# A change to a kernel

A Trainium2 kernel in raw Bass. Each change is traced through the code before it is run; then its result is given, and at the end why.

## The inputs

From the reference program:

~~~python
kernel_name = 'mk_recurrent_d1_jaxref_r8_f07194'
_drawn_inputs = setup_inputs
def setup_inputs(seed: int=0):
    np.random.seed(seed)
    _w = jnp.asarray
    def _L0_attn_setup():
        import jax, jax.numpy as jnp
        import numpy as np
        key = jax.random.key(seed)
        ks = jax.random.split(key, 5)
        B, S, D = (1, 512, 256)
        H, Dh = (16, 128)
        scale = 1.0 / np.sqrt(D).astype(np.float32)
        return {'x': jax.random.normal(ks[0], (B, S, D), dtype=jnp.float32), 'W_K': jax.random.normal(ks[1], (H, Dh, D), dtype=jnp.float32) * scale, 'W_Q': jax.random.normal(ks[2], (H, Dh, D), dtype=jnp.float32) * scale, 'W_V': jax.random.normal(ks[3], (H, Dh, D), dtype=jnp.float32) * scale, 'W_O': jax.random.normal(ks[4], (D, H * Dh), dtype=jnp.float32) * scale}
    _L0_attn_in = _L0_attn_setup()
    def _L0_ffn_setup():
        import jax, jax.numpy as jnp
        import numpy as np
        B_, S, D = (4, 512, 256)
        OUT = 256
        E, R = (8, 16)
        ALPHA = 32.0
        SCALING = ALPHA / R
        key = jax.random.key(seed)
        ks = jax.random.split(key, 6)
        x = jax.random.normal(ks[0], (B_, S, D), dtype=jnp.float32)
        W_base = jax.random.normal(ks[1], (OUT, D), dtype=jnp.float32) * D ** (-0.5)
        b_base = jax.random.normal(ks[2], (OUT,), dtype=jnp.float32) * 0.01
        router_W = jax.random.normal(ks[3], (E, D), dtype=jnp.float32) * D ** (-0.5)
        A = jax.random.normal(ks[4], (E, R, D), dtype=jnp.float32) * D ** (-0.5)
        Bw = jax.random.normal(ks[5], (E, OUT, R), dtype=jnp.float32) * 0.02
        return {'x': x, 'W_base': W_base, 'b_base': b_base, 'router_W': router_W, 'A': A, 'Bw': Bw}
    _L0_ffn_in = _L0_ffn_setup()
    _d = {'L0_attn_x': _L0_attn_in['x'], 'L0_attn_W_K': _L0_attn_in['W_K'], 'L0_attn_W_Q': _L0_attn_in['W_Q'], 'L0_attn_W_V': _L0_attn_in['W_V'], 'L0_attn_W_O': _L0_attn_in['W_O'], 'L0_ffn_W_base': _L0_ffn_in['W_base'], 'L0_ffn_b_base': _L0_ffn_in['b_base'], 'L0_ffn_router_W': _L0_ffn_in['router_W'], 'L0_ffn_A': _L0_ffn_in['A'], 'L0_ffn_Bw': _L0_ffn_in['Bw']}
    _x0 = _d['L0_attn_x']
    _d['L0_attn_x'] = jax.random.normal(jax.random.fold_in(jax.random.key(seed), 1), (1, 2048, 256), dtype=_x0.dtype)
    del _x0
    return _d
def setup_inputs(seed=0):
    import zlib
    import numpy as np
    out = dict(_drawn_inputs(seed))
    spreads = {}
    factors = {'L0_ffn_b_base': 25.325}
    for name, (base, spread) in spreads.items():
        noise = np.random.default_rng([zlib.crc32(name.encode()), seed]).standard_normal(out[name].shape)
        drawn = base * np.exp(spread * noise) if base else spread * noise
        out[name] = jnp.asarray(drawn.astype(out[name].dtype))
    for name, factor in factors.items():
        out[name] = (out[name] * factor).astype(out[name].dtype)
    return out
~~~

## The kernel

This version passes the check below. Parts that the changes do not touch are left out, as marked.

~~~python
from collections import namedtuple
from contextlib import ExitStack
import concourse.bass as bass
from concourse import mybir
ALU = mybir.AluOpType
ACT = mybir.ActivationFunctionType
AX = mybir.AxisListType.X
F32 = mybir.dt.float32
F32R = mybir.dt.float32r
BF16 = mybir.dt.bfloat16
P = 128
TB = 4
BW = TB * P
LAG = 3
PROBS = LAG + 1
SCORE_BANKS = 3
AUX_BANKS = 3
MASKED = -1.0e10
SCALING = 2.0
EPS = 1e-5
Score = namedtuple("Score", "n head g kt")
Value = namedtuple("Value", "n head g kt")
RowMax = namedtuple("RowMax", "aux head g q c last")
Project = namedtuple("Project", "aux ev which head b")
ProjectV = namedtuple("ProjectV", "aux ev pair b half")
SplitZ = namedtuple("SplitZ", "gi")
Sums = namedtuple("Sums", "aux gi")
Out = namedtuple("Out", "aux gi half")
Normed = namedtuple("Normed", "aux ev c b")
Spread = namedtuple("Spread", "aux head g")
Base = namedtuple("Base", "b")
def number(kinds):
    plan, aux, ev = [], 0, 0
    for kind, args in kinds:
        if kind in (Normed, Project, ProjectV):
            plan.append(kind(aux, ev, *args))
            ev += 1
        elif kind in (RowMax, Spread, Sums, Out):
            plan.append(kind(aux, *args))
        else:
            plan.append(kind(*args))
            continue
        aux += 1
    return plan, aux, ev
def row_maxes(head, g, blocks=None):
    return [(RowMax, (head, g, q, c)) for c in (range(g + 1) if blocks is None else blocks) for q in range(TB)]
def mark_last(kinds):
    left = {}
    for kind, args in kinds:
        if kind is RowMax:
            left[args[:2]] = left.get(args[:2], 0) + 1
    whole = {args[:2] for kind, args in kinds if kind is RowMax and args[3] == args[1]}
    marked = []
    for kind, args in kinds:
        if kind is RowMax:
            left[args[:2]] -= 1
            args += (left[args[:2]] == 0 and args[:2] in whole,)
        marked.append((kind, args))
    return marked
def start_jobs(NB):
    kinds = [(Normed, (c, b)) for b in range(NB) for c in range(2)]
    kinds += [(Project, (w, 0, b)) for b in range(2) for w in "kq"] + [(Project, ("q", 0, 2))]
    return kinds + row_maxes(0, 0) + row_maxes(0, 1) + row_maxes(0, 2, (0, 1))
SCHEDULE = (
    "V11 w | w V01 V00 | w | Pk02 Pq03 V10 v z7 s7 | "
    "v o70 | v o71 | M0212 M0222 v Z0 Pk03 | v M0202 S0 M0232 | M0330 M0320 v | M0332 v M0310 B02 | M0311 O00 v M0322 "
    "| v M0302 | "
    "M0312 O01 v M0300 | v | M0323 Pq10 v Z1 Pq11 V21 M0303 | v | M0313 v S1 | M0333 v | v M0331 Pk10 | M0321 v "
    "M0301 | V20 O10 M1010 v | v M1000 M1030 | v M1020 O11 M1100 | v B03 | "
    "M1110 v | v | v M1130 Z2 V30 V31 Pk11 | v | v | M1111 M1121 v Pq12 | v S2 | M1210 M1220 v O20 | v | "
    "M1211 v | v M1101 | v M1200 M1120 | v | M1231 v O21 M1131 | v | M1201 v M1221 M1230 | "
    "v | v | v Z3 | v S3 Pk12 | "
    "O30 v | Pq13 O31 v | M1232 v M1222 Z4 | Pk13 M1212 v | S4 M1300 v M1202 | M1332 M1322 O40 v M1310 | v "
    "M1302 M1312 O41 | v M1321 B12 | "
    "v M1330 | M1303 v | M1323 v Pq20 Z5 Pq21 Pk20 | v S5 M1331 | v | M1311 v M1301 O50 | v | M2010 v M1320 | "
    "v M1333 M1313 | v | M2100 O51 M2020 v | v B13 M2120 | "
    "v M2000 | v | v M2130 M2110 Pk21 Z6 | v S6 | v | M2121 v M2030 | Pq22 O60 v | v | M2131 M2200 v O61 | v "
    "| v | M2111 v M2101 | v M2211 | v | M2221 v | M2201 v M2230 M2220 M2210 M2231 "
)
AFTER_LAST = "w w w z7 s7 o70 o71"
def plan_program(PAIRS, NB):
# ... lines 82 to 85 left out
    kinds, values = start_jobs(NB), iter(range(len(steps)))
    def follow(codes, i):
        for code in codes.split():
            what, digits = code[0], tuple(int(digit) for digit in code[1:] if digit.isdigit())
            if what in "wzso" and i == 0:
                continue
            if what in "vw":
                m = next(values)
                kinds.append((Value, (m, *steps[m])))
            elif what in "ZSOzso":
                gi = (i if what.isupper() else i - 1) * groups + digits[0]
                kinds.append(({"Z": SplitZ, "S": Sums, "O": Out}[what.upper()], (gi, *digits[1:])))
            elif what == "V":
                kinds.append((ProjectV, (i, *digits)))
            elif 2 * i + digits[0] < 2 * PAIRS:
                head = 2 * i + digits[0]
                which = (code[1], head) if what == "P" else (head,)
                kinds.append(({"P": Project, "M": RowMax, "B": Spread}[what], (*which, *digits[1:])))
    for n, step in enumerate(steps):
        kinds.append((Score, (n, *step)))
        follow(listed[n % tiles], n // tiles)
    follow(AFTER_LAST, PAIRS)
    assert next(values, None) is None
    kinds.insert(kinds.index((Sums, (groups * PAIRS - 1,))), (Base, (0,)))
    return number(mark_last(kinds))
def on_vector(score):
    return score.g >= 2 and score.kt < TB * score.g and score.kt % 6 > 0
def attention_layer(nc, x, wqk, wv, wo, ffn_w, lora_b, bias, out):
    S, D = x.shape[1], x.shape[2]
    DC = D // P
    NT, NB = S // P, S // BW
    H = wqk.shape[1]
    PAIRS = H // 2
    E = 8
    R = lora_b.shape[0] // E
    FW = D + E + E * R
    SCALE = float(P) ** -0.5
    assert DC == 2 and NT == TB * NB and H % 2 == 0 and E * R == P
    plan, AUX_JOBS, _ = plan_program(PAIRS, NB)
    TILES = 2 * TB * NB * (NB + 1) // 2
    GROUPS = 2 * NB
    with ExitStack() as ctx:
        def sb(name, shape, dt=F32):
            return ctx.enter_context(nc.sbuf_tensor(name, shape, dt))
        def sem(name):
            return ctx.enter_context(nc.semaphore(name))
        xT_hi, xT_lo = (sb(f"xT_{s}", [P, DC, S], F32R) for s in ("hi", "lo"))
        kT_hi, kT_lo = (sb(f"kT_{s}", [P, 6, BW], F32R) for s in ("hi", "lo"))
        qT_hi, qT_lo = (sb(f"qT_{s}", [P, NB, BW], F32R) for s in ("hi", "lo"))
        v_hi, v_lo = (sb(f"v_{s}", [P, NT, 2 * P], F32R) for s in ("hi", "lo"))
        probs = sb("probs", [P, PROBS, BW])
        p_hi, p_lo = (sb(f"p_{s}", [P, PROBS, BW], F32R) for s in ("hi", "lo"))
        z_hi, z_lo = (sb(f"z_{s}", [P, BW], F32R) for s in ("hi", "lo"))
        colsum = sb("colsum", [P, 2, BW])
        shift = sb("shift", [P, NB, TB, P], F32R)
        partmax = sb("partmax", [P, NB, TB, NB])
        rowmax = sb("rowmax", [P, NB, TB])
        negmax = sb("negmax", [P, 2, BW])
        rinv = sb("rinv", [P, 2, TB])
        acc = sb("acc", [P, NT, D])
        wraw = sb("wraw", [P, 3, BW])
        wqk_hi, wqk_lo = (sb(f"wqk_{s}", [P, 2, 2, DC, P], F32R) for s in ("hi", "lo"))
        wv_hi, wv_lo = (sb(f"wv_{s}", [P, DC, 2 * P], F32R) for s in ("hi", "lo"))
        wo_hi, wo_lo = (sb(f"wo_{s}", [P, 2, D], F32R) for s in ("hi", "lo"))
        ident = sb("ident", [P, P])
        neg_ident = sb("neg_ident", [P, P])
        ident_bf = sb("ident_bf", [P, P], BF16)
        mask_bf = sb("mask_bf", [P, P], BF16)
        mask_rows = sb("mask_rows", [P, BW])
        zeros = sb("zeros", [P, P])
        wait_slot = sb("wait_slot", [P, AUX_BANKS])
        ones = sb("ones", [P, P])
        ones_r = sb("ones_r", [P, P], F32R)
# ... lines 159 to 169 left out
        ps = ctx.enter_context(nc.psum_tensor("ps", [P, 8, BW], F32))
        st = [ps[:, k, :] for k in range(SCORE_BANKS)]
        zb = [ps[:, SCORE_BANKS + k, :] for k in range(2)]
        aux = [ps[:, SCORE_BANKS + 2 + k, :] for k in range(AUX_BANKS)]
        x_in = [sem(f"x_in{b}") for b in range(NB)]
        wqk_in, wv_in, wo_in = sem("wqk_in"), sem("wv_in"), sem("wo_in")
        weight_hi = sem("weight_hi")
        wqk_ready, wv_ready, wo_ready = sem("wqk_ready"), sem("wv_ready"), sem("wo_ready")
        consts = sem("consts")
        made = sem("made")
# ... lines 180 to 184 left out
        aux_full = sem("aux_full")
        aux_hi = sem("aux_hi")
        aux_free = sem("aux_free")
        max_ready = sem("max_ready")
        shift_ready = sem("shift_ready")
        scores_ready = sem("scores_ready")
        shifted = sem("shifted")
        probs_ready = sem("probs_ready")
        hi_ready = sem("hi_ready")
        lo_ready = sem("lo_ready")
# ... lines 195 to 197 left out
        ffn_in = sem("ffn_in")
# ... lines 199 to 209 left out
        stored = sem("stored")
        def k_slot(head, b):
            return NB + b if head % 2 and b < 2 else b
        shifts_before = [0]
        for job in plan:
            if isinstance(job, Score):
                shifts_before.append(shifts_before[-1] + on_vector(job))
        SLOTS = 2
        def tiles_out(job):
            return job.gi * TB + 2 * job.half
        def columns(t):
            return P * (t.kt % TB) if t.kt // TB == t.g else 0
        def tiles_until(gi):
            return gi // GROUPS * TILES + sum(TB * (k % NB + 1) for k in range(gi % GROUPS + 1))
        def mm3(dst, w_hi, w_lo, m_hi, m_lo, first=True, last=True):
            nc.tensor.matmul(dst, w_hi, m_hi, start=first, stop=False)
            nc.tensor.matmul(dst, w_hi, m_lo, start=False, stop=False)
            return nc.tensor.matmul(dst, w_lo, m_hi, start=False, stop=last)
        def ffn_banks(b):
            return ps[:, TB * (b % 2):TB * (b % 2 + 1), :]
        def routed_T(b):
            return ffn_banks(b + 1)[:, TB - 1, :].rearrange("p (t n) -> p t n", t=TB)
        def f32(ap):
            return ap.bitcast(F32)
        def evacuated(job):
            src = aux[job.aux % AUX_BANKS]
            if isinstance(job, Normed):
                cols = slice(job.b * BW, (job.b + 1) * BW)
                return src, xT_hi[:, job.c, cols], xT_lo[:, job.c, cols]
            if isinstance(job, ProjectV):
                t = TB * job.b + 2 * job.half
                return (src.rearrange("p (t n) -> p t n", t=2), v_hi[:, t:t + 2, :], v_lo[:, t:t + 2, :])
            hi, lo = (qT_hi, qT_lo) if job.which == "q" else (kT_hi, kT_lo)
            slot = job.b if job.which == "q" else k_slot(job.head, job.b)
            return src, hi[:, slot, :], lo[:, slot, :]
        block = ctx.enter_context(nc.Block())
        @block.sync
        def _(sp):
            xt = x[0].rearrange("(b t p) d -> b p t d", p=P, t=TB)
            for b in range(NB):
                sp.dma_start(acc[:, TB * b:TB * (b + 1), :], xt[b]).then_inc(x_in[b], 16)
                if b == 0:
                    sp.dma_start(wraw[:, 0, :], wqk[:, 0, :]).then_inc(wqk_in, 16)
                    sp.dma_start(wraw[:, 1, :], wv[:, 0, :]).then_inc(wv_in, 16)
                    sp.dma_start(wraw[:, 2, :], wo[:, 0, :]).then_inc(wo_in, 16)
            def loads(i, last):
                sp.wait_ge(wqk_ready, 2 * i + 1)
                sp.dma_start(wraw[:, 0, :], wqk[:, 2 * i + 1, :] if last else
                             wqk[:, 2 * i + 1, :]).then_inc(wqk_in, 16)
                if last:
                    return
                for raw, src, ready, arrived in ((1, wv, wv_ready, wv_in), (2, wo, wo_ready, wo_in)):
                    sp.wait_ge(ready, i + 1)
                    sp.dma_start(wraw[:, raw, :], src[:, i + 1, :])\
                      .then_inc(arrived, 16)
                sp.wait_ge(wqk_ready, 2 * i + 2)
                sp.dma_start(wraw[:, 0, :], wqk[:, 2 * i + 2, :])\
                  .then_inc(wqk_in, 16)
            for i in range(PAIRS - 1):
                loads(i, False)
            loads(PAIRS - 1, True)
            sp.wait_ge(wqk_ready, H)
            sp.wait_ge(wv_ready, PAIRS)
            sp.wait_ge(wo_ready, PAIRS)
            for c in range(DC):
                sp.dma_start(wraw[:, c, 0:FW], ffn_w[:, c, :]).then_inc(ffn_in, 16)
            sp.dma_start(wraw[:, 2, 0:D], lora_b).then_inc(ffn_in, 16)
            sp.dma_start(wraw[:, 2, D:2 * D], bias.partition_broadcast(P)).then_inc(ffn_in, 16)
            out_t = out[0].rearrange("(b t p) d -> b p t d", p=P, t=TB)
            sp.wait_ge(lo_ready, PAIRS * TILES)
            sp.wait_ge(sum_done, PAIRS * TILES)
            for b in range(NB):
                k = b % 2
                if b >= 2:
                    sp.wait_ge(result, b - 1)
                sp.dma_start(probs[:, 2 * k:2 * k + 2, :].rearrange("p a (t d) -> p (a t) d", d=D), xt[b])\
                  .then_inc(x_again[k], 16)
                if b:
                    sp.wait_ge(result, b)
                    sp.dma_start(out_t[b - 1], acc[:, TB * (b - 1):TB * b, :]).then_inc(stored, 16)
            sp.wait_ge(result, NB)
            sp.dma_start(out_t[NB - 1], acc[:, TB * (NB - 1):, :]).then_inc(stored, 16)
            sp.wait_ge(stored, 16 * NB)
        @block.gpsimd
        def _(pool):
            def split_weights(raw, hi, lo, arrived, count, nth, ready):
                pool.wait_ge(arrived, count)
                nc.gpsimd.tensor_tensor(hi, raw, zeros[:, 0:1].broadcast_to([P, raw.shape[-1]]), ALU.add)\
                  .then_inc(weight_hi, 1)
                pool.wait_ge(weight_hi, nth)
                nc.gpsimd.tensor_tensor(lo, raw, f32(hi), ALU.subtract).then_inc(ready, 1)
            def flat(t):
                return t.rearrange("p a b -> p (a b)") if len(t.shape) == 3 else t.rearrange("p a b c -> p (a b c)")
            nc.gpsimd.memset(ident[:, :], 0.0).then_inc(made, 1)
            nc.gpsimd.memset(neg_ident[:, :], 0.0).then_inc(made, 1)
            nc.gpsimd.memset(ident_bf[:, :], 0.0).then_inc(made, 1)
            nc.gpsimd.memset(mask_bf[:, :], 0.0).then_inc(made, 1)
            nc.gpsimd.memset(mask_rows[:, :], 0.0).then_inc(made, 1)
            nc.gpsimd.memset(zeros[:, :], 0.0)
            nc.gpsimd.memset(ones[:, :], 1.0).then_inc(made, 1)
            for e in range(E):
                nc.gpsimd.memset(rank[:, :, e:e + 1], float(E - e))
            pool.wait_ge(made, 6)
            diagonal = dict(compare_op=ALU.not_equal, base=0, pattern=[[-1, P]], channel_multiplier=1)
            nc.gpsimd.affine_select(out=ident[:, :], in_=ident[:, :], fill=1.0, **diagonal)
            nc.gpsimd.affine_select(out=neg_ident[:, :], in_=neg_ident[:, :], fill=-1.0, **diagonal)
            nc.gpsimd.affine_select(out=ident_bf[:, :], in_=ident_bf[:, :], fill=1.0, **diagonal)
            nc.gpsimd.affine_select(out=mask_bf[:, :], in_=mask_bf[:, :], compare_op=ALU.is_ge, fill=MASKED,
                                    base=0, pattern=[[1, P]], channel_multiplier=-1)
            nc.gpsimd.affine_select(out=mask_rows[:, BW - P:], in_=mask_rows[:, BW - P:], compare_op=ALU.is_ge,
                                    fill=MASKED, base=0, pattern=[[-1, P]], channel_multiplier=1)
            nc.gpsimd.tensor_copy(ones_r[:, :], ones[:, :]).then_inc(consts, 1)
            split_weights(wraw[:, 0, :], flat(wqk_hi[:, 0]), flat(wqk_lo[:, 0]), wqk_in, 16, 1, wqk_ready)
            split_weights(wraw[:, 1, :], flat(wv_hi[:, :, :]), flat(wv_lo[:, :, :]), wv_in, 16, 2, wv_ready)
            def make_shift(job, block_no):
                pool.wait_ge(max_ready, block_no)
                k = job.g
                nc.gpsimd.tensor_tensor(
                    shift[:, k, :, :], neg_ident[:, None, :].broadcast_to([P, TB, P]),
                    rowmax[:, k, :][:, :, None].broadcast_to([P, TB, P]), ALU.mult).then_inc(shift_ready, 1)
            normed_jobs = sum(isinstance(job, Normed) for job in plan)
            pool.wait_ge(aux_full, normed_jobs)
            nc.gpsimd.memset(acc[:, :, :], 0.0).then_inc(out_added, SLOTS)
            blocks, his = 0, 2
            for job in plan:
                if isinstance(job, RowMax) and job.last:
                    blocks += 1
                    make_shift(job, blocks)
                elif isinstance(job, Out):
                    for k in range(2):
                        pool.wait_ge(out_scaled, tiles_out(job) + k + 1)
                        dst = acc[:, TB * (job.gi % NB) + 2 * job.half + k, :]
                        nc.gpsimd.tensor_tensor(dst, dst, scaled[:, k, :], ALU.add).then_inc(out_added, 1)
                if not isinstance(job, Score):
                    continue
                n, c0 = job.n, columns(job)
                gi = job.head * NB + job.g
                total, tile = colsum[:, gi % 2, :], probs[:, n % PROBS, :]
                pool.wait_ge(probs_ready, n + 1)
                if job.kt == 0:
                    if job.g == 0:
# ... lines 351 to 386 left out
        def _(act):
            act.wait_ge(moments_done, 1)
            nc.scalar.activation(rstd[:, 1, :], rstd[:, 0, :], ACT.Sqrt).then_inc(sqrt_done, 1)
            sums_aux = {job.gi: job.aux for job in plan if isinstance(job, Sums)}
            for job in plan:
                if isinstance(job, (Normed, Project, ProjectV)):
                    src, hi, _ = evacuated(job)
                    act.wait_ge(aux_full, job.aux + 1)
                    nc.scalar.activation(hi, src, ACT.Copy).then_inc(aux_hi, 1)
                elif isinstance(job, Score):
                    n, c0 = job.n, columns(job)
                    k = n % PROBS
                    if on_vector(job):
                        act.wait_ge(shifted, shifts_before[n] + 1)
                    else:
                        act.wait_ge(scores_ready, n + 1)
                    if n >= PROBS:
                        act.wait_ge(sum_done, n - PROBS + 1)
                    src = st[n % SCORE_BANKS][:, c0:]
                    nc.scalar.activation(probs[:, k, c0:], src, ACT.Exp, scale=SCALE).then_inc(probs_ready, 1)
                    nc.scalar.activation(p_hi[:, k, c0:], src, ACT.Exp, scale=SCALE).then_inc(hi_ready, 1)
                elif isinstance(job, Out):
                    act.wait_ge(aux_full, job.aux + 1)
                    if job.half == 0:
                        act.wait_ge(aux_free, sums_aux[job.gi] + 1)
                    for k in range(2):
                        act.wait_ge(out_added, tiles_out(job) + k + 1)
                        q = 2 * job.half + k
                        nc.scalar.activation(scaled[:, k, :], aux[job.aux % AUX_BANKS][:, k * D:(k + 1) * D],
                                             ACT.Copy, scale=rinv[:, job.gi % 2, q:q + 1])\
                          .then_inc(out_scaled, 1)
                elif isinstance(job, SplitZ):
                    act.wait_ge(z_full, job.gi + 1)
                    nc.scalar.activation(z_hi[:, :], zb[job.gi % 2], ACT.Copy).then_inc(z_hi_ready, 1)
            for b in range(NB):
                act.wait_ge(routedT, b + 1)
                nc.scalar.activation(rT_hi[:, :, :], routed_T(b), ACT.Copy).then_inc(routedT_hi, 1)
                act.wait_ge(lora_done, b + 1)
                if b == 1:
                    act.wait_ge(out_added, SLOTS + TB * GROUPS * PAIRS)
                if b >= 2:
                    act.wait_ge(attended, b - 1)
                nc.scalar.activation(gate[:, b % 2, :, :], ffn_banks(b)[:, :, 0:D], ACT.Silu).then_inc(gated, 1)
        @block.vector
        def _(dve):
# ... lines 432 to 451 left out
            nc.vector.scalar_tensor_tensor(rstd[:, 5, :], rstd[:, 4, :], 1.5, r, ALU.add, ALU.mult)\
              .then_inc(normed, 1)
            dve.wait_ge(normed, 6)
            for t in range(NT):
                nc.vector.tensor_scalar(acc[:, t, :], acc[:, t, :], moments[:, t, 0:1], rstd[:, 5, t:t + 1],
                                        ALU.subtract, ALU.mult).then_inc(normed, 1)
            dve.wait_ge(consts, 1)
            def lo_part(n, c0):
                k = n % PROBS
                dve.wait_ge(hi_ready, n + 1)
                nc.vector.tensor_tensor(p_lo[:, k, c0:], probs[:, k, c0:], f32(p_hi[:, k, c0:]), ALU.subtract)\
                  .then_inc(lo_ready, 1)
            waiting, spread_out = [], None
            for job in plan:
                if isinstance(job, (Normed, Project, ProjectV)):
                    src, hi, lo = evacuated(job)
                    dve.wait_ge(aux_hi, job.ev + 1)
                    nc.vector.tensor_tensor(lo, src, f32(hi), ALU.subtract).then_inc(aux_free, 1)
                elif isinstance(job, RowMax):
                    src = aux[job.aux % AUX_BANKS]
                    dst = partmax[:, job.g, job.q, job.c:job.c + 1]
                    dve.wait_ge(aux_full, job.aux + 1)
                    if job.c < job.g:
                        nc.vector.reduce_max(dst, src, axis=AX).then_inc(aux_free, 1)
                    else:
                        w = P * (job.q + 1)
                        k = job.aux % AUX_BANKS
                        nc.vector.memset(wait_slot[:, k:k + 1], 0.0)
                        nc.vector.tensor_tensor_reduce(
                            out=masked_row[:, k, 0:w], in0=src[:, 0:w], in1=mask_rows[:, BW - w:], scale=1.0,
                            scalar=-3.0e38, op0=ALU.add, op1=ALU.max, accum_out=dst).then_inc(aux_free, 1)
                    if job.last:
                        dve.wait_ge(aux_free, job.aux + 1)
                        nc.vector.reduce_max(rowmax[:, job.g, :], partmax[:, job.g, :, 0:job.g + 1],
                                             axis=AX).then_inc(max_ready, 1)
                elif isinstance(job, Spread):
                    dve.wait_ge(aux_full, job.aux + 1)
                    nc.vector.tensor_copy(negmax[:, job.g - 2, :], aux[job.aux % AUX_BANKS])\
                      .then_inc(aux_free, 1)
                    spread_out = job.aux
                elif isinstance(job, Score):
                    if on_vector(job):
                        bank = st[job.n % SCORE_BANKS]
                        if spread_out is not None:
                            dve.wait_ge(aux_free, spread_out + 1)
                            spread_out = None
                        dve.wait_ge(scores_ready, job.n + 1)
                        nc.vector.tensor_tensor(bank, bank, negmax[:, job.g - 2, :], ALU.add)\
                          .then_inc(shifted, 1)
                    if waiting:
                        lo_part(*waiting.pop(0))
                    waiting.append((job.n, columns(job)))
                elif isinstance(job, Value):
                    while waiting and waiting[0][0] <= job.n:
                        lo_part(*waiting.pop(0))
                elif isinstance(job, SplitZ):
                    dve.wait_ge(z_hi_ready, job.gi + 1)
                    nc.vector.tensor_tensor(z_lo[:, :], zb[job.gi % 2], f32(z_hi[:, :]), ALU.subtract)\
                      .then_inc(z_lo_ready, 1)
# ... lines 511 to 518 left out
            def bcast(ap, k):
                return ap[:, :, None].broadcast_to([P, TB, k])
# ... lines 521 to 524 left out
                def chain(op):
                    nonlocal step
                    step += 1
                    op.then_inc(routing, 1)
                    dve.wait_ge(routing, step)
# ... lines 530 to 541 left out
            for b in range(NB):
# ... lines 543 to 548 left out
                k, a = b % 2, acc[:, TB * b:TB * (b + 1), :]
                dve.wait_ge(out_added, SLOTS + TB * (GROUPS * (PAIRS - 1) + NB + b + 1))
                nc.vector.tensor_tensor(a, a, gate[:, k, :, :], ALU.mult).then_inc(attended, 1)
                dve.wait_ge(attended, b + 1)
                dve.wait_ge(x_again[k], 16 * (b // 2 + 1))
                nc.vector.tensor_tensor(a, a, probs[:, 2 * k:2 * k + 2, :].rearrange("p a (t d) -> p (a t) d", d=D),
                                        ALU.add).then_inc(result, 1)
        @block.tensor
        def _(pe):
            pe.wait_ge(consts, 1)
            def base(b, tiles):
                for t in tiles:
                    tok = TB * b + t
                    tile = slice(tok * P, (tok + 1) * P)
                    for c in range(DC):
                        w_hi, w_lo = (w[:, c].rearrange("p a b c -> p (a b c)")[:, 0:FW] for w in (wqk_hi, wqk_lo))
                        op = mm3(ffn_banks(b)[:, t, 0:FW], xT_hi[:, c, tile], xT_lo[:, c, tile], w_hi, w_lo,
                                 c == 0, c == DC - 1)
                    for w in (wv_hi, wv_lo):
                        op = nc.tensor.matmul(ffn_banks(b)[:, t, 0:D], ones_r[0:1, :], w[0:1, 1, :],
                                              start=False, stop=True, skip_group_check=True)
                if t == TB - 1:
                    op.then_inc(base_full, 1)
            made = {}
            for job in plan:
# ... lines 574 to 606 left out
                elif isinstance(job, RowMax):
                    if (job.head, job.g, job.c) not in made:
                        made[job.head, job.g, job.c] = job.aux
                        pe.wait_ge(aux_free, max(made["q", job.head, job.g], made["k", job.head, job.c]) + 1)
                    w = P * (job.q + 1) if job.c == job.g else BW
                    nc.tensor.matmul(dst[:, 0:w], qT_hi[:, job.g, job.q * P:(job.q + 1) * P],
                                     kT_hi[:, k_slot(job.head, job.c), 0:w], start=True, stop=True)\
                      .then_inc(aux_full, 1)
                elif isinstance(job, Spread):
                    pe.wait_ge(shift_ready, job.head * NB + job.g + 1)
                    nc.tensor.matmul(dst, ones_r[:, :], shift[:, job.g, :, :].rearrange("p t n -> p (t n)"),
                                     start=True, stop=True).then_inc(aux_full, 1)
                elif isinstance(job, Score):
                    n, c0 = job.n, columns(job)
                    if job.kt == 0:
                        pe.wait_ge(shift_ready, job.head * NB + job.g + 1)
                    if n >= SCORE_BANKS:
                        pe.wait_ge(hi_ready, n - SCORE_BANKS + 1)
                    dst = st[n % SCORE_BANKS][:, c0:]
                    slot, tile = k_slot(job.head, job.kt // TB), slice(P * (job.kt % TB), P * (job.kt % TB + 1))
                    op = mm3(dst, kT_hi[:, slot, tile], kT_lo[:, slot, tile], qT_hi[:, job.g, c0:],
                             qT_lo[:, job.g, c0:], True, on_vector(job))
                    if job.kt // TB == job.g:
                        nc.tensor.matmul(dst[:, 0:P], ident_bf[:, :], mask_bf[:, :], start=False, stop=False)
                    if not on_vector(job):
                        op = nc.tensor.matmul(dst, ones_r[:, :],
                                              shift[:, job.g, :, :].rearrange("p t n -> p (t n)")[:, c0:],
                                              start=False, stop=True)
                    op.then_inc(scores_ready, 1)
                elif isinstance(job, Value):
                    n, c0 = job.n, columns(job)
                    gi, k = job.head * NB + job.g, n % PROBS
                    if job.head % 2 == 0 and job.kt == TB * job.g:
                        pe.wait_ge(aux_free, made["v", job.head // 2, job.kt // TB] + 1)
                    pe.wait_ge(lo_ready, n + 1)
                    dst = zb[gi % 2][:, c0:]
                    cols = slice(P * (job.head % 2), P * (job.head % 2 + 1))
# ... lines 644 to 686 left out
def kernel(L0_attn_x, L0_attn_W_K, L0_attn_W_Q, L0_attn_W_V, L0_attn_W_O, L0_ffn_W_base, L0_ffn_b_base,
# ... lines 688 to 693 left out
    H, Dh, D = L0_attn_W_Q.shape
    DC = D // 128
    def chunked(w):
        w = np.asarray(w)
        w = w.reshape(w.shape[:-1] + (DC, 128))
        return np.moveaxis(w, (-1, -2), (0, -2))
    wqk = f(np.stack([chunked(L0_attn_W_Q), chunked(L0_attn_W_K)], axis=2)).reshape(128, H, 2 * DC * Dh)
    wv = chunked(np.asarray(L0_attn_W_V).reshape(H // 2, 2 * Dh, D))
    wv = f(wv).reshape(128, H // 2, DC * 2 * Dh)
    wo = f(np.asarray(L0_attn_W_O).reshape(D, H, Dh).transpose(2, 1, 0)).reshape(Dh, H // 2, 2 * D)
    E, R, _ = L0_ffn_A.shape
    ffn_w = np.concatenate([np.asarray(L0_ffn_W_base), np.asarray(L0_ffn_router_W),
                            np.asarray(L0_ffn_A).reshape(E * R, D)], axis=0)
    ffn_w = f(chunked(ffn_w))
    lora_b = f(np.asarray(L0_ffn_Bw).transpose(0, 2, 1)).reshape(E * R, D)
# ... lines 709 to 711 left out
    args = [nc.dram_tensor(f"{n}_dram", a.shape, mybir.dt.from_np(a.dtype), kind="ExternalInput").ap()
            for n, a in arrays.items()]
    out = nc.dram_tensor("out_dram", x.shape, mybir.dt.from_np(x.dtype), kind="ExternalOutput").ap()
# ... lines 715 to 718 left out
~~~

## The check

Each version is built for the chip and then run in the instruction-level simulator with its race detector on. The run must end, and the outputs must be finite and agree with the reference within bounds. A version can fail by a data race, a semaphore race, a deadlock, NaN or inf, wrong values, a read of memory that it has not written, or a refusal by the build. The simulator fills memory that was never written with NaN and refuses most reads of bytes that still belong to an earlier tile.

## Change 1, to the kernel above

~~~diff
--- before.py
+++ after.py
@@ -27,7 +27,6 @@
 Sums = namedtuple("Sums", "aux gi")
 Out = namedtuple("Out", "aux gi half")
 Normed = namedtuple("Normed", "aux ev c b")
-Spread = namedtuple("Spread", "aux head g")
 Base = namedtuple("Base", "b")
 def number(kinds):
     plan, aux, ev = [], 0, 0
@@ -35,7 +34,7 @@
         if kind in (Normed, Project, ProjectV):
             plan.append(kind(aux, ev, *args))
             ev += 1
-        elif kind in (RowMax, Spread, Sums, Out):
+        elif kind in (RowMax, Sums, Out):
             plan.append(kind(aux, *args))
         else:
             plan.append(kind(*args))
@@ -63,17 +62,17 @@
     return kinds + row_maxes(0, 0) + row_maxes(0, 1) + row_maxes(0, 2, (0, 1))
 SCHEDULE = (
     "V11 w | w V01 V00 | w | Pk02 Pq03 V10 v z7 s7 | "
-    "v o70 | v o71 | M0212 M0222 v Z0 Pk03 | v M0202 S0 M0232 | M0330 M0320 v | M0332 v M0310 B02 | M0311 O00 v M0322 "
+    "v o70 | v o71 | M0212 M0222 v Z0 Pk03 | v M0202 S0 M0232 | M0330 M0320 v | M0332 v M0310 | M0311 O00 v M0322 "
     "| v M0302 | "
     "M0312 O01 v M0300 | v | M0323 Pq10 v Z1 Pq11 V21 M0303 | v | M0313 v S1 | M0333 v | v M0331 Pk10 | M0321 v "
-    "M0301 | V20 O10 M1010 v | v M1000 M1030 | v M1020 O11 M1100 | v B03 | "
+    "M0301 | V20 O10 M1010 v | v M1000 M1030 | v M1020 O11 M1100 | v | "
     "M1110 v | v | v M1130 Z2 V30 V31 Pk11 | v | v | M1111 M1121 v Pq12 | v S2 | M1210 M1220 v O20 | v | "
     "M1211 v | v M1101 | v M1200 M1120 | v | M1231 v O21 M1131 | v | M1201 v M1221 M1230 | "
     "v | v | v Z3 | v S3 Pk12 | "
     "O30 v | Pq13 O31 v | M1232 v M1222 Z4 | Pk13 M1212 v | S4 M1300 v M1202 | M1332 M1322 O40 v M1310 | v "
-    "M1302 M1312 O41 | v M1321 B12 | "
+    "M1302 M1312 O41 | v M1321 | "
     "v M1330 | M1303 v | M1323 v Pq20 Z5 Pq21 Pk20 | v S5 M1331 | v | M1311 v M1301 O50 | v | M2010 v M1320 | "
-    "v M1333 M1313 | v | M2100 O51 M2020 v | v B13 M2120 | "
+    "v M1333 M1313 | v | M2100 O51 M2020 v | v M2120 | "
     "v M2000 | v | v M2130 M2110 Pk21 Z6 | v S6 | v | M2121 v M2030 | Pq22 O60 v | v | M2131 M2200 v O61 | v "
     "| v | M2111 v M2101 | v M2211 | v | M2221 v | M2201 v M2230 M2220 M2210 M2231 "
 )
@@ -100,7 +99,7 @@
             elif 2 * i + digits[0] < 2 * PAIRS:
                 head = 2 * i + digits[0]
                 which = (code[1], head) if what == "P" else (head,)
-                kinds.append(({"P": Project, "M": RowMax, "B": Spread}[what], (*which, *digits[1:])))
+                kinds.append(({"P": Project, "M": RowMax}[what], (*which, *digits[1:])))
     for n, step in enumerate(steps):
         kinds.append((Score, (n, *step)))
         follow(listed[n % tiles], n // tiles)
@@ -108,8 +107,6 @@
     assert next(values, None) is None
     kinds.insert(kinds.index((Sums, (groups * PAIRS - 1,))), (Base, (0,)))
     return number(mark_last(kinds))
-def on_vector(score):
-    return score.g >= 2 and score.kt < TB * score.g and score.kt % 6 > 0
 def attention_layer(nc, x, wqk, wv, wo, ffn_w, lora_b, bias, out):
     S, D = x.shape[1], x.shape[2]
     DC = D // P
@@ -137,10 +134,9 @@
         p_hi, p_lo = (sb(f"p_{s}", [P, PROBS, BW], F32R) for s in ("hi", "lo"))
         z_hi, z_lo = (sb(f"z_{s}", [P, BW], F32R) for s in ("hi", "lo"))
         colsum = sb("colsum", [P, 2, BW])
-        shift = sb("shift", [P, NB, TB, P], F32R)
         partmax = sb("partmax", [P, NB, TB, NB])
         rowmax = sb("rowmax", [P, NB, TB])
-        negmax = sb("negmax", [P, 2, BW])
+        maxrow = sb("maxrow", [P, NB, BW])
         rinv = sb("rinv", [P, 2, TB])
         acc = sb("acc", [P, NT, D])
         wraw = sb("wraw", [P, 3, BW])
@@ -148,7 +144,6 @@
         wv_hi, wv_lo = (sb(f"wv_{s}", [P, DC, 2 * P], F32R) for s in ("hi", "lo"))
         wo_hi, wo_lo = (sb(f"wo_{s}", [P, 2, D], F32R) for s in ("hi", "lo"))
         ident = sb("ident", [P, P])
-        neg_ident = sb("neg_ident", [P, P])
         ident_bf = sb("ident_bf", [P, P], BF16)
         mask_bf = sb("mask_bf", [P, P], BF16)
         mask_rows = sb("mask_rows", [P, BW])
@@ -171,6 +166,7 @@
         st = [ps[:, k, :] for k in range(SCORE_BANKS)]
         zb = [ps[:, SCORE_BANKS + k, :] for k in range(2)]
         aux = [ps[:, SCORE_BANKS + 2 + k, :] for k in range(AUX_BANKS)]
+        max_dram = nc.dram_tensor("max_dram", (H * NB, BW), F32, kind="Internal").ap()
         x_in = [sem(f"x_in{b}") for b in range(NB)]
         wqk_in, wv_in, wo_in = sem("wqk_in"), sem("wv_in"), sem("wo_in")
         weight_hi = sem("weight_hi")
@@ -186,9 +182,11 @@
         aux_hi = sem("aux_hi")
         aux_free = sem("aux_free")
         max_ready = sem("max_ready")
-        shift_ready = sem("shift_ready")
+        max_out = sem("max_out")
+        max_spread = [sem(f"max_spread{g}") for g in range(NB)]
+        bits_set = sem("bits_set")
+        seeded = sem("seeded")
         scores_ready = sem("scores_ready")
-        shifted = sem("shifted")
         probs_ready = sem("probs_ready")
         hi_ready = sem("hi_ready")
         lo_ready = sem("lo_ready")
@@ -210,10 +208,7 @@
         stored = sem("stored")
         def k_slot(head, b):
             return NB + b if head % 2 and b < 2 else b
-        shifts_before = [0]
-        for job in plan:
-            if isinstance(job, Score):
-                shifts_before.append(shifts_before[-1] + on_vector(job))
+        scores = [job for job in plan if isinstance(job, Score)]
         SLOTS = 2
         def tiles_out(job):
             return job.gi * TB + 2 * job.half
@@ -221,10 +216,10 @@
             return P * (t.kt % TB) if t.kt // TB == t.g else 0
         def tiles_until(gi):
             return gi // GROUPS * TILES + sum(TB * (k % NB + 1) for k in range(gi % GROUPS + 1))
-        def mm3(dst, w_hi, w_lo, m_hi, m_lo, first=True, last=True):
-            nc.tensor.matmul(dst, w_hi, m_hi, start=first, stop=False)
-            nc.tensor.matmul(dst, w_hi, m_lo, start=False, stop=False)
-            return nc.tensor.matmul(dst, w_lo, m_hi, start=False, stop=last)
+        def mm3(dst, w_hi, w_lo, m_hi, m_lo, first=True, last=True, seed=False):
+            nc.tensor.matmul(dst, w_hi, m_hi, start=first, stop=False, skip_group_check=seed)
+            nc.tensor.matmul(dst, w_hi, m_lo, start=False, stop=False, skip_group_check=seed)
+            return nc.tensor.matmul(dst, w_lo, m_hi, start=False, stop=last, skip_group_check=seed)
         def ffn_banks(b):
             return ps[:, TB * (b % 2):TB * (b % 2 + 1), :]
         def routed_T(b):
@@ -252,29 +247,41 @@
                     sp.dma_start(wraw[:, 0, :], wqk[:, 0, :]).then_inc(wqk_in, 16)
                     sp.dma_start(wraw[:, 1, :], wv[:, 0, :]).then_inc(wv_in, 16)
                     sp.dma_start(wraw[:, 2, :], wo[:, 0, :]).then_inc(wo_in, 16)
-            def loads(i, last):
-                sp.wait_ge(wqk_ready, 2 * i + 1)
-                sp.dma_start(wraw[:, 0, :], wqk[:, 2 * i + 1, :] if last else
-                             wqk[:, 2 * i + 1, :]).then_inc(wqk_in, 16)
-                if last:
-                    return
-                for raw, src, ready, arrived in ((1, wv, wv_ready, wv_in), (2, wo, wo_ready, wo_in)):
-                    sp.wait_ge(ready, i + 1)
-                    sp.dma_start(wraw[:, raw, :], src[:, i + 1, :])\
-                      .then_inc(arrived, 16)
-                sp.wait_ge(wqk_ready, 2 * i + 2)
-                sp.dma_start(wraw[:, 0, :], wqk[:, 2 * i + 2, :])\
-                  .then_inc(wqk_in, 16)
-            for i in range(PAIRS - 1):
-                loads(i, False)
-            loads(PAIRS - 1, True)
-            sp.wait_ge(wqk_ready, H)
-            sp.wait_ge(wv_ready, PAIRS)
-            sp.wait_ge(wo_ready, PAIRS)
-            for c in range(DC):
-                sp.dma_start(wraw[:, c, 0:FW], ffn_w[:, c, :]).then_inc(ffn_in, 16)
-            sp.dma_start(wraw[:, 2, 0:D], lora_b).then_inc(ffn_in, 16)
-            sp.dma_start(wraw[:, 2, D:2 * D], bias.partition_broadcast(P)).then_inc(ffn_in, 16)
+            def weights(raw, src, nth, ready, count, arrived):
+                sp.wait_ge(ready, count)
+                sp.dma_start(wraw[:, raw, :], src[:, nth, :]).then_inc(arrived, 16)
+            def ffn_weights():
+                sp.wait_ge(wqk_ready, H)
+                sp.wait_ge(wv_ready, PAIRS)
+                sp.wait_ge(wo_ready, PAIRS)
+                for c in range(DC):
+                    sp.dma_start(wraw[:, c, 0:FW], ffn_w[:, c, :]).then_inc(ffn_in, 16)
+                sp.dma_start(wraw[:, 2, 0:D], lora_b).then_inc(ffn_in, 16)
+                sp.dma_start(wraw[:, 2, D:2 * D], bias.partition_broadcast(P)).then_inc(ffn_in, 16)
+            blocks = 0
+            for job in plan:
+                if isinstance(job, RowMax) and job.last:
+                    blocks += 1
+                    row = max_dram[job.head * NB + job.g]
+                    sp.wait_ge(max_ready, blocks)
+                    sp.dma_start(row.rearrange("(t p) -> p t", p=P), rowmax[:, job.g, :]).then_inc(max_out, 16)
+                    sp.wait_ge(max_out, 16 * blocks)
+                    if job.head:
+                        sp.wait_ge(seeded, tiles_until((job.head - 1) * NB + job.g))
+                    sp.dma_start(maxrow[:, job.g, :], row.partition_broadcast(P)).then_inc(max_spread[job.g], 16)
+                if not isinstance(job, Score):
+                    continue
+                i, at, last = job.n // TILES, job.n % TILES, job.n // TILES == PAIRS - 1
+                if at == 0:
+                    weights(0, wqk, 2 * i + 1, wqk_ready, 2 * i + 1, wqk_in)
+                if at == 1 and not last:
+                    weights(1, wv, i + 1, wv_ready, i + 1, wv_in)
+                if at == 10 and not last:
+                    weights(2, wo, i + 1, wo_ready, i + 1, wo_in)
+                if at == 12 and not last:
+                    weights(0, wqk, 2 * i + 2, wqk_ready, 2 * i + 2, wqk_in)
+                if at == 12 and last:
+                    ffn_weights()
             out_t = out[0].rearrange("(b t p) d -> b p t d", p=P, t=TB)
             sp.wait_ge(lo_ready, PAIRS * TILES)
             sp.wait_ge(sum_done, PAIRS * TILES)
@@ -301,7 +308,6 @@
             def flat(t):
                 return t.rearrange("p a b -> p (a b)") if len(t.shape) == 3 else t.rearrange("p a b c -> p (a b c)")
             nc.gpsimd.memset(ident[:, :], 0.0).then_inc(made, 1)
-            nc.gpsimd.memset(neg_ident[:, :], 0.0).then_inc(made, 1)
             nc.gpsimd.memset(ident_bf[:, :], 0.0).then_inc(made, 1)
             nc.gpsimd.memset(mask_bf[:, :], 0.0).then_inc(made, 1)
             nc.gpsimd.memset(mask_rows[:, :], 0.0).then_inc(made, 1)
@@ -309,10 +315,9 @@
             nc.gpsimd.memset(ones[:, :], 1.0).then_inc(made, 1)
             for e in range(E):
                 nc.gpsimd.memset(rank[:, :, e:e + 1], float(E - e))
-            pool.wait_ge(made, 6)
+            pool.wait_ge(made, 5)
             diagonal = dict(compare_op=ALU.not_equal, base=0, pattern=[[-1, P]], channel_multiplier=1)
             nc.gpsimd.affine_select(out=ident[:, :], in_=ident[:, :], fill=1.0, **diagonal)
-            nc.gpsimd.affine_select(out=neg_ident[:, :], in_=neg_ident[:, :], fill=-1.0, **diagonal)
             nc.gpsimd.affine_select(out=ident_bf[:, :], in_=ident_bf[:, :], fill=1.0, **diagonal)
             nc.gpsimd.affine_select(out=mask_bf[:, :], in_=mask_bf[:, :], compare_op=ALU.is_ge, fill=MASKED,
                                     base=0, pattern=[[1, P]], channel_multiplier=-1)
@@ -321,21 +326,12 @@
             nc.gpsimd.tensor_copy(ones_r[:, :], ones[:, :]).then_inc(consts, 1)
             split_weights(wraw[:, 0, :], flat(wqk_hi[:, 0]), flat(wqk_lo[:, 0]), wqk_in, 16, 1, wqk_ready)
             split_weights(wraw[:, 1, :], flat(wv_hi[:, :, :]), flat(wv_lo[:, :, :]), wv_in, 16, 2, wv_ready)
-            def make_shift(job, block_no):
-                pool.wait_ge(max_ready, block_no)
-                k = job.g
-                nc.gpsimd.tensor_tensor(
-                    shift[:, k, :, :], neg_ident[:, None, :].broadcast_to([P, TB, P]),
-                    rowmax[:, k, :][:, :, None].broadcast_to([P, TB, P]), ALU.mult).then_inc(shift_ready, 1)
             normed_jobs = sum(isinstance(job, Normed) for job in plan)
             pool.wait_ge(aux_full, normed_jobs)
             nc.gpsimd.memset(acc[:, :, :], 0.0).then_inc(out_added, SLOTS)
-            blocks, his = 0, 2
+            his = 2
             for job in plan:
-                if isinstance(job, RowMax) and job.last:
-                    blocks += 1
-                    make_shift(job, blocks)
-                elif isinstance(job, Out):
+                if isinstance(job, Out):
                     for k in range(2):
                         pool.wait_ge(out_scaled, tiles_out(job) + k + 1)
                         dst = acc[:, TB * (job.gi % NB) + 2 * job.half + k, :]
@@ -387,6 +383,13 @@
         def _(act):
             act.wait_ge(moments_done, 1)
             nc.scalar.activation(rstd[:, 1, :], rstd[:, 0, :], ACT.Sqrt).then_inc(sqrt_done, 1)
+            def seed(job):
+                if job.kt == 0:
+                    act.wait_ge(max_spread[job.g], 16 * (job.head + 1))
+                q = columns(job) // P
+                nc.scalar.activation(st[job.n % SCORE_BANKS].rearrange("p (t n) -> p t n", t=TB)[:, q:, :],
+                                     maxrow[:, job.g, :].rearrange("p (t n) -> p t n", t=TB)[:, q:, :],
+                                     ACT.Copy, scale=-1.0).then_inc(seeded, 1)
             sums_aux = {job.gi: job.aux for job in plan if isinstance(job, Sums)}
             for job in plan:
                 if isinstance(job, (Normed, Project, ProjectV)):
@@ -396,15 +399,18 @@
                 elif isinstance(job, Score):
                     n, c0 = job.n, columns(job)
                     k = n % PROBS
-                    if on_vector(job):
-                        act.wait_ge(shifted, shifts_before[n] + 1)
-                    else:
-                        act.wait_ge(scores_ready, n + 1)
+                    if n == 0:
+                        act.wait_ge(bits_set, 1)
+                        for ahead in scores[:SCORE_BANKS]:
+                            seed(ahead)
+                    act.wait_ge(scores_ready, n + 1)
                     if n >= PROBS:
                         act.wait_ge(sum_done, n - PROBS + 1)
                     src = st[n % SCORE_BANKS][:, c0:]
                     nc.scalar.activation(probs[:, k, c0:], src, ACT.Exp, scale=SCALE).then_inc(probs_ready, 1)
                     nc.scalar.activation(p_hi[:, k, c0:], src, ACT.Exp, scale=SCALE).then_inc(hi_ready, 1)
+                    if n + SCORE_BANKS < len(scores):
+                        seed(scores[n + SCORE_BANKS])
                 elif isinstance(job, Out):
                     act.wait_ge(aux_full, job.aux + 1)
                     if job.half == 0:
@@ -461,7 +467,7 @@
                 dve.wait_ge(hi_ready, n + 1)
                 nc.vector.tensor_tensor(p_lo[:, k, c0:], probs[:, k, c0:], f32(p_hi[:, k, c0:]), ALU.subtract)\
                   .then_inc(lo_ready, 1)
-            waiting, spread_out = [], None
+            waiting = []
             for job in plan:
                 if isinstance(job, (Normed, Project, ProjectV)):
                     src, hi, lo = evacuated(job)
@@ -484,20 +490,7 @@
                         dve.wait_ge(aux_free, job.aux + 1)
                         nc.vector.reduce_max(rowmax[:, job.g, :], partmax[:, job.g, :, 0:job.g + 1],
                                              axis=AX).then_inc(max_ready, 1)
-                elif isinstance(job, Spread):
-                    dve.wait_ge(aux_full, job.aux + 1)
-                    nc.vector.tensor_copy(negmax[:, job.g - 2, :], aux[job.aux % AUX_BANKS])\
-                      .then_inc(aux_free, 1)
-                    spread_out = job.aux
                 elif isinstance(job, Score):
-                    if on_vector(job):
-                        bank = st[job.n % SCORE_BANKS]
-                        if spread_out is not None:
-                            dve.wait_ge(aux_free, spread_out + 1)
-                            spread_out = None
-                        dve.wait_ge(scores_ready, job.n + 1)
-                        nc.vector.tensor_tensor(bank, bank, negmax[:, job.g - 2, :], ALU.add)\
-                          .then_inc(shifted, 1)
                     if waiting:
                         lo_part(*waiting.pop(0))
                     waiting.append((job.n, columns(job)))
@@ -556,6 +549,11 @@
         @block.tensor
         def _(pe):
             pe.wait_ge(consts, 1)
+            for bank in st:
+                for q in range(TB):
+                    op = nc.tensor.matmul(bank[:, q * P:(q + 1) * P], ones_r[:, :], ones_r[:, :], start=q == 0,
+                                          stop=True, skip_group_check=True)
+            op.then_inc(bits_set, 1)
             def base(b, tiles):
                 for t in tiles:
                     tok = TB * b + t
@@ -612,26 +610,16 @@
                     nc.tensor.matmul(dst[:, 0:w], qT_hi[:, job.g, job.q * P:(job.q + 1) * P],
                                      kT_hi[:, k_slot(job.head, job.c), 0:w], start=True, stop=True)\
                       .then_inc(aux_full, 1)
-                elif isinstance(job, Spread):
-                    pe.wait_ge(shift_ready, job.head * NB + job.g + 1)
-                    nc.tensor.matmul(dst, ones_r[:, :], shift[:, job.g, :, :].rearrange("p t n -> p (t n)"),
-                                     start=True, stop=True).then_inc(aux_full, 1)
                 elif isinstance(job, Score):
                     n, c0 = job.n, columns(job)
-                    if job.kt == 0:
-                        pe.wait_ge(shift_ready, job.head * NB + job.g + 1)
-                    if n >= SCORE_BANKS:
-                        pe.wait_ge(hi_ready, n - SCORE_BANKS + 1)
+                    pe.wait_ge(seeded, n + 1)
                     dst = st[n % SCORE_BANKS][:, c0:]
                     slot, tile = k_slot(job.head, job.kt // TB), slice(P * (job.kt % TB), P * (job.kt % TB + 1))
                     op = mm3(dst, kT_hi[:, slot, tile], kT_lo[:, slot, tile], qT_hi[:, job.g, c0:],
-                             qT_lo[:, job.g, c0:], True, on_vector(job))
+                             qT_lo[:, job.g, c0:], False, True, seed=True)
                     if job.kt // TB == job.g:
-                        nc.tensor.matmul(dst[:, 0:P], ident_bf[:, :], mask_bf[:, :], start=False, stop=False)
-                    if not on_vector(job):
-                        op = nc.tensor.matmul(dst, ones_r[:, :],
-                                              shift[:, job.g, :, :].rearrange("p t n -> p (t n)")[:, c0:],
-                                              start=False, stop=True)
+                        op = nc.tensor.matmul(dst[:, 0:P], ident_bf[:, :], mask_bf[:, :], start=False, stop=True,
+                                              skip_group_check=True)
                     op.then_inc(scores_ready, 1)
                 elif isinstance(job, Value):
                     n, c0 = job.n, columns(job)
~~~

### Trace

1. Hunks in order.
 - `Spread`, the `B..` codes and `on_vector` go, so aux numbers shift.
 - SBUF: `shift`, `negmax` and `neg_ident` go, and `maxrow [P, NB, BW]` comes.
 - DRAM: `max_dram (H*NB, BW)` comes.
 - Semaphores: `shift_ready` and `shifted` go; `max_out`, `max_spread[g]`, `bits_set` and `seeded` come.
 - `mm3` gains `seed`.
 - SP walks the plan, moving row maxima through DRAM and loading weights at tiles 0, 1, 10 and 12 of a pair.
 - Pool loses `make_shift`; `made` is waited to 5.
 - ACT seeds score banks with -max.
 - DVE loses the negmax copy and the add.
 - PE sets the bits once, waits `seeded`, and accumulates with start False.

2. Are any names or counts left behind? The `made` increments are now ident, ident_bf, mask_bf, mask_rows and ones, which is 5. The `zeros` memset carries none, as before. Printed lines show no use of `neg_ident`, `shifts_before` or `shift_ready`. SBUF loses 8 + 4 + 0.5 KiB per partition and gains 8 KiB, so space shrinks.

3. Does a matmul with start False really add to the ScalarE seed? The Trainium skill's PSUM page says ScalarE writes do not alter has_written, and that a matmul without first_mm adds only where the bit is set. The prologue does, per bank, q=0 with start True on columns 0:128, clearing the bank's bits and setting those columns. Then q=1..3 with start False overwrite and set 128:512. M is 128, so all quadrants are covered. Three banks are ready when `bits_set` becomes 1, and ACT waits for it before its first seed. Later writes to `st` are `mm3(..., False, True, seed=True)` and the mask matmul with start False. `Base` uses banks 0..3 but is inserted before the last `Sums`, after every Score, and no seed follows because of `n + SCORE_BANKS < len(scores)`. The bits stay set throughout.

4. Do the seeded columns match? Score kt = 4g+1 has c0 = 128, q = 1; the seed writes blocks 1..3, and PE writes `[c0:]`. A full tile has c0 = 0 and all 512 columns. The seed is fp32 into PSUM, legal for ScalarE. The value is scale -1 times max, the sum the old ones × shift matmul produced.

5. Bank handover: seeds go in order of n. Seeds 0, 1, 2 come at ACT's Score 0, then seed n+3 after Score n. PE Score n waits `seeded >= n+1`. Example n = 3: seed 3 follows both Exp reads of n = 0 in bank 0, so the removed `hi_ready` wait is implied on a strict FIFO ACT queue. Is ACT's own write after its read a hazard? The preceding Exps only read this bank, and the seed is queued behind them; no read follows an unwaited write. PE has finished the bank before ACT reads it, because `op.then_inc(scores_ready, 1)` sits on the last matmul (the mask matmul on a diagonal tile) and matmuls complete in order. No two engines share the bank at once.

6. Data through DRAM: DVE increments `max_ready` per last RowMax in plan order; SP counts `blocks` in the same order. The store puts partition p, column t at t*128+p, the token order of the row. SP waits `max_out` 16*blocks before the broadcast load, so the DRAM read follows the landed write. Each block has its own row, head*4+g; the largest is 63 of 64. The broadcast load gives each partition all 512 values. `max_out` has one DMA in flight at a time, so no mixed increments arise.

7. Overwriting `maxrow[:, g]`: the load for (head, g) waits `seeded >= tiles_until((head-1)*NB+g)`. For (1,0) that is 4, the number of seeds reading head 0 g0. For (2,3) it is `tiles_until(7)` = 80. For (3,1) it is 80+12 = 92. Each covers exactly the last reader. ACT waits `max_spread[g] >= 16*(head+1)`; the next increment on it comes only after that group's seeds.

8. Overwriting `rowmax[:, g]` by DVE while SP's store reads it: (1,0) is reduced after entry 22. DVE's `lo_part` has by then waited hi_ready for tile 0, which needed the seed, the spread and so `max_out`. For (1,3) the reduce is at entry 60 and head 0 g3 starts at tile 24. For (2,1) it is entry 75 against tile 44. All close through `dve.wait_ge(hi_ready, n + 1)`.

9. Can seeding three tiles ahead deadlock? A group starting at n needs its last RowMax at an entry no later than n-3.
 - Head 0: g0 and g1 complete before Score 0.
 - g2 starts at 12 with its seed after Score 9; its last RowMax, M0232, is in entry 7.
 - g3 starts at 24, seed after 21; M0301 is in entry 19.
 - Head 1: g0 at 40, last in 22. g1 at 44, seed after 41, M1131 in 37.
 - g2 at 52, seed after 49, M1202 in 48. g3 at 64, seed after 61, M1313 in 60.
 - Next pair: g0 at 80, M2030 in 69; g1 at 84, M2101 in 75.
 The closest, entries 48 and 60, still precede the ACT step that waits. PE reaches entry 48 with Score 48, whose seed was issued after Score 45. Value 45 there needs hi_ready 46, already issued. No cycle.

10. Can SP hang in its merged loop? Tile 0 waits wqk_ready 2i+1, tile 1 wv_ready i+1, tile 10 wo_ready i+1, tile 12 wqk_ready 2i+2. The Pool splits lie in left-out lines. Their consumers bound them: O00 in entry 10 needs the pair's wo, and Pq10 in entry 14 needs the odd head's wqk. PE cannot go past those without them. While SP waits at 12, the next spread it owes is g3 in entry 19, needed only by the seed after Score 21. Pool's `probs_ready` waits up to that point are met by tiles whose spread SP has already done. In the last pair `ffn_weights()` at 12 waits totals that those same splits give. For pair 0, the start splits give wqk_ready 1 and wv_ready 1 at once. The SP `seeded` waits are old: 24 at entry 48, 40 at entry 60, 80 at entry 99.

11. Removed waits, besides PE's `hi_ready` wait and those of Spread: PE's `shift_ready`, Pool's `max_ready` and DVE's `shifted` chain. Does `p_hi` slot reuse still hold? ACT Score n waits scores_ready n+1, and Value n-4 precedes Score n on PE. `p_lo` follows hi_ready as before. `mask_rows`, `ident_bf` and `ones_r` still follow `consts`.

12. Aux renumbering: `aux` counters, waits and `masked_row` slots all derive from job.aux, and each Spread removed both one aux_full and one aux_free increment. The allocation wait is in left-out lines but goes by the same numbers.

13. Operand legality: the store has 4-byte runs, 512 elements, slow but within descriptor limits. SP issues HWDGE with no cast. The Trainium skill does not say that a short-run store is refused. The prologue's `skip_group_check=True` covers start False groups, as do the mm3 and mask calls.

14. Weighing: no certain fault was found. The riskiest new access is PE accumulating onto a ScalarE seed; the prologue matmuls and `pe.wait_ge(seeded, n + 1)` close it. Remaining doubt lies in the hidden Pool splits against SP's order, the scattered store at build, and ACT's own unwaited bank reuse. The forecast is that it passes.

Verdict before the run: it passes the check (chance of passing: 80 in 100).

### Result

The version was refused by the build.

~~~text
ValueError: Your last dimension for max_dram ap.ap=[[1, 128], [128, 4]] isn't contiguous! This results in O(n) DMAs for 1 element each. Fix or silence with `dma_start(..., allow_slow_non_contiguous=True)` or `with nc.allow_non_contiguous_dma(reason=...)`, which add [1, 1] padding
  line 703, in kernel: attention_layer(nc, *args, out)
  line 241, in attention_layer: @block.sync
  line 267, in _: sp.dma_start(row.rearrange("(t p) -> p t", p=P), rowmax[:, job.g, :]).then_inc(max_out, 16)
~~~

## Trying a fix

The message refuses the SP store of `rowmax[:, job.g, :]` into `row.rearrange("(t p) -> p t", p=P)`. The pattern `[[1, 128], [128, 4]]` is the DRAM side: 128 partitions one element apart, then 4 columns 128 elements apart, so every 4-byte value is its own run. Change 1 set this off by making the store reorder the maxima into token order. A repair can supply a store whose last dimension has step 1, with the order restored elsewhere. With "(p t) -> p t" the pattern is [[4, 128], [1, 4]], and the broadcast row then holds token t*128+n at n*4+t. The ScalarE read of `maxrow` in `seed` can undo that order by its access pattern. The broadcast load reads the 512 values contiguously, so it has no such slip.

~~~diff
--- before.py
+++ after.py
@@ -265,5 +265,5 @@
                     row = max_dram[job.head * NB + job.g]
                     sp.wait_ge(max_ready, blocks)
-                    sp.dma_start(row.rearrange("(t p) -> p t", p=P), rowmax[:, job.g, :]).then_inc(max_out, 16)
+                    sp.dma_start(row.rearrange("(p t) -> p t", t=TB), rowmax[:, job.g, :]).then_inc(max_out, 16)
                     sp.wait_ge(max_out, 16 * blocks)
                     if job.head:
@@ -389,5 +389,5 @@
                 q = columns(job) // P
                 nc.scalar.activation(st[job.n % SCORE_BANKS].rearrange("p (t n) -> p t n", t=TB)[:, q:, :],
-                                     maxrow[:, job.g, :].rearrange("p (t n) -> p t n", t=TB)[:, q:, :],
+                                     maxrow[:, job.g, :].rearrange("p (n t) -> p t n", t=TB)[:, q:, :],
                                      ACT.Copy, scale=-1.0).then_inc(seeded, 1)
             sums_aux = {job.gi: job.aux for job in plan if isinstance(job, Sums)}
~~~

The store now has runs of four adjacent elements on both sides. The seed view takes column n of block t from n*4+t, where partition n stored its maximum for block t, so the values match, including slices from q. Bytes, waits and counts stay the same. The strided ScalarE read is an ordinary free-dimension step. What remains is a fault that the build stopped short of, such as the left-out Pool splits against the merged SP order, or accumulation on the seed. Chance of passing: 77 in 100.

The patched version failed with a data race.

~~~text
RaceCondition: Single-core race (core 0)
WRITE(ps) without proper synchronization with prior op READ(ps) which is Activation instruction #19, but this WRITE is only synchronized with Activation instructions through #15.
Prior Instruction I-2926 : ACT Activation out=[dt.float32r@p_hi_set:[[2048, 128], [1, 512]]] in=[dt.float32@ps_set:[[4096, 128], [1, 512]], 0, 0.08838834764831845, 0] func=ActivationFunctionType.Exp  update:S[hi_ready]++1
Current Instruction I-2927 : ACT Activation out=[dt.float32@ps_set+384:[[4096, 128], [1, 128]]] in=[dt.float32@maxrow_set+3:[[2048, 128], [4, 128]], 0, -1, 0] func=ActivationFunctionType.Copy  update:S[seeded]++1
~~~

### A second try, on top of the first

The first fault is gone: the build accepts the store, and a race that it hid now shows. The prior op, I-2926, is the ScalarE Exp into `p_hi`, reading score bank 0 as Activation instruction #19. The current op, I-2927, is the ScalarE seed, writing from column 384 of that bank. Column 384 means q = 3, so this is the seed of tile 3, called right after the Exps of tile 0 with bank 3 % 3 = 0. ScalarE is known complete only through #15. Change 1 dropped PE's `hi_ready` wait and relied on queue order between two ScalarE instructions. Every later `seed(scores[n + SCORE_BANKS])` has the same slip. A repair can wait for the second Exp's completion, `hi_ready` n+1, before the seed; it covers the earlier Exp too. The three first seeds follow no Exp.

~~~diff
--- before.py
+++ after.py
@@ -411,4 +411,5 @@
                     nc.scalar.activation(p_hi[:, k, c0:], src, ACT.Exp, scale=SCALE).then_inc(hi_ready, 1)
                     if n + SCORE_BANKS < len(scores):
+                        act.wait_ge(hi_ready, n + 1)
                         seed(scores[n + SCORE_BANKS])
                 elif isinstance(job, Out):
~~~

The Exp into `p_hi` raises `hi_ready` to n+1 and stands before the wait in the same queue, so the wait cannot deadlock, and the next increment comes from an Exp issued after it. PE stays ordered by `seeded`. The wait adds no memory and changes no count. The run stopped at the first seed after an Exp, so a later fault may still show, most likely in the left-out Pool waits that once followed `max_ready`, or in SP's merged order. Chance of passing: 76 in 100.

The patched version passed the check.

The run confirms both repairs together: the build takes the store and the check reports no race. The wait before the seed was not run without the new store order, and the patched version was not run on a chip. The patch cures the fault and keeps seeding three tiles ahead. It gives up any overlap of a seed with the `p_hi` Exp queued just before it. The wait could equally stand inside `seed`, for tiles from 3 on.

## Why change 1 failed

Two rules decide the case. The first comes from the build's message: it refuses a DMA side whose last dimension is not contiguous unless the call or a surrounding `nc.allow_non_contiguous_dma` allows it. The Trainium skill's page "DMA: Bandwidth & Descriptors" gives the cost behind it, one descriptor per element. Before the change the printed loads and stores kept their innermost dimension contiguous, and the maxima did not pass through DRAM.

The second rule comes from the race report: the check does not take queue order between two ScalarE instructions as proof that the earlier one has finished reading. A write over what it reads needs a wait that covers its completion, or an explicit drain. Before the change PE was the first to overwrite a score bank after its Exps, and it waited `hi_ready` to n - SCORE_BANKS + 1 before that. The seed made ScalarE the first writer after the Exps, with no such wait of its own.

On a chip. The build refuses this version, so no program exists and nothing reaches a chip.

The trace in hindsight. Step 13 went wrong. It saw that "the store has 4-byte runs, 512 elements, slow but within descriptor limits" and took the want of a known refusal as leave to build. Step 6 had already worked out t*128+p, which makes the last step 128. The DMA page's advice to rearrange such a pattern was a warning to follow up.

Step 5 also went wrong: it called the removed `hi_ready` wait "implied on a strict FIFO ACT queue" and let the seed overwrite a bank on that alone. The first try's run reported exactly this write after a read. The Trainium skill's page "VectorE: DVE Perf Modes" reports a same-engine read after write going stale without a semaphore. That hazard is a different one, but it already made queue order weak evidence. Step 14 listed both the scattered store and the unwaited bank reuse as doubts, and still forecast a pass.

To carry over. When a change adds a DMA with a rearranged DRAM side, write out its [step, count] pairs: in raw Bass this builder refuses a last dimension that, as the message puts it, isn't contiguous (here a step of 128) unless the code allows it explicitly. A layout changed on the store must be matched where the data is read back. When a write moves to the compute engine that reads the same bytes, give it a wait on that read's completion or an explicit drain; queue order there does not satisfy this race detector.
